# Graph convolution: filtered edge messages gathered, weighted and scatter-added onto nodes

A Trainium2 kernel in Tile, and a series of changes to it. Each change is traced through the code, then its result is given.

Edges are processed in quads of 512 by one software-pipelined loop, in which iteration `i` runs successive stages of neighbouring quads on the tensor, scalar and vector engines. Node features are normalised, projected, split into three bf16 parts and written to `tab`, and each quad gathers its rows with a one-hot matmul over a window of that table. Plain quads sum equal sources inside a chunk and scatter-add into one of four DRAM accumulators, while every few quads are sorted instead and summed on chip into `accT` by `unit_pe` and `unit_evac`. Side work is attached through `at(i, point, fn)` and runs at fixed points of an iteration, in the order "L", "A0", "D0", "D1", "A1", "PE2", "A2", "D2", "S". A final loop adds the accumulators, applies the output layers and writes `out`.

## The inputs

The reference program's inputs, by name, type and shape:

~~~text
x: float32 [6250, 128]
src: int32 [200000]
dst: int32 [200000]
edge_attr_20: float32 [200000, 20]
edge_weight1: float32 [200000, 1]
L0_gnn_W_in: float32 [128, 128]
L0_gnn_W_f1: float32 [20, 128]
L0_gnn_b_f1: float32 [128]
L0_gnn_W_f2: float32 [128, 128]
L0_gnn_b_f2: float32 [128]
L0_gnn_W_o1: float32 [128, 128]
L0_gnn_b_o1: float32 [128]
L0_gnn_W_o2: float32 [128, 128]
L0_gnn_b_o2: float32 [128]
~~~

## The kernel

This version passes the check below. Parts that the changes do not touch are left out, as marked.

~~~python
from contextlib import ExitStack
import concourse.bass as bass
import concourse.tile as tile
from concourse import mybir
from concourse._compat import with_exitstack
F32 = mybir.dt.float32
BF16 = mybir.dt.bfloat16
I32 = mybir.dt.int32
I16 = mybir.dt.int16
F16 = mybir.dt.float16
AF = mybir.ActivationFunctionType
ALU = mybir.AluOpType
AX = mybir.AxisListType
PSUM = bass.MemoryType.PSUM
DRAM = bass.MemoryType.DRAM
SP = mybir.EngineType.SP
EPS = 1e-5
P = 128
SC = 1024
SEG = 512
GRP = 16
CAP = 32
OVC = 64
SLOTS = GRP * CAP + OVC
MP0 = 5
MPGAPS = (3, 2, 3)
MPEND = 4
RND = 6
RKQ = 8
PW = 386
PREP_GAP = 9
TAIL_AHEAD = 5
WIN = 42
NR = 3 * WIN
NACC = 4
EARLY_N = 256
@with_exitstack
def tile_gnn(ctx: ExitStack, tc: tile.TileContext, x, fB, cT, srcT, srcr, dstr, win_, wf1, wf2, bias, bo1c, wo1,
             wo2, consts, ident, out, n_edges):
    nc = tc.nc
    N = out.shape[0]
    NP = x.shape[0]
    NB, RB, BE = fB.shape
    EP = NB * BE
    KF = 6 * RB
    K1 = KF + 3
    FE = RB * BE // P
    NSC = EP // SC
    HALF = NSC // 2
    spread = big(NSC)
    NCH = -(-n_edges // P)
    NQ = -(-NCH // 4)
    NPT = NP // P
    groups = node_groups(NP)
    tgroups = [(g * 512, min(4, (NP - g * 512) // P)) for g in range(-(-NP // 512))]
    NG = len(groups)
    caps = base_caps(NP, NSC)
    ACC_R = NP + P
    ZR = 10 if ACC_R % 10 == 0 else 1
    K1_END, K2_END, K3_END = 2, 8, 140
    Z2, Z3 = [0,0,1,1,2,2,3,3,4,4], [5+2*j for j in range(10)]
    CE = min(128, EP // P)
    GN = NP // GRP
    mpq = sorted_quads(NQ)
    mpi = {q: n for n, q in enumerate(mpq)}
    plain = {q: n for n, q in enumerate(q for q in range(NQ) if q not in mpi)}
    scat = [0] * (NQ + 12)
    for q in range(NQ):
        if q not in mpi:
            scat[q + 3] += min(4, NCH - 4 * q)
    for q in mpq[1::2]:
        scat[q + 9] += 1
    RET = max(120, sum(scat) - 64)
    ret_at = min(i for i in range(len(scat)) if sum(scat[:i + 1]) >= RET)
    cp = ctx.enter_context(tc.tile_pool(name="cp", bufs=1))
    dp = ctx.enter_context(tc.tile_pool(name="dp", bufs=1, space=DRAM))
    edge = ctx.enter_context(ExitStack())
    ld = edge.enter_context(tc.tile_pool(name="ld", bufs=3))
    wk = edge.enter_context(tc.tile_pool(name="wk", bufs=2))
    sp_ = edge.enter_context(tc.tile_pool(name="sp", bufs=5))
    ps = edge.enter_context(tc.tile_pool(name="ps", bufs=2, space=PSUM))
    accs = []
    for k in range(NACC):
        a_ = dp.tile([ACC_R, P], F32, name=f"acc{k}")
        accs.append(a_)
    tab = dp.tile([NP * 3, P], BF16, name="tab")
    reld = dp.tile([NSC, SC], BF16, name="reld")
    src16 = dp.tile([NSC, SC], I16, name="src16")
    fsd = dp.tile([NB, 6, RB * BE], BF16, name="fsd")
    dropd = dp.tile([P, EP // P], BF16, name="dropd")
    con = cp.tile([P, 16], F32, name="con")
# ... lines 92 to 94 left out
    idt = cp.tile([P, P], F32, name="idt")
    x_sb = cp.tile([P, NPT, P], F32, name="x_sb")
    win_sb = cp.tile([P, P], F32, name="win_sb")
    w1f = wk.tile([K1, P], F32, tag="a", name="w1f")
    w2 = cp.tile([P, P], F32, name="w2")
    bf = cp.tile([3, P], F32, name="bf")
    bo2b = cp.tile([P, P], F32, name="bo2b")
    bo1_sb = cp.tile([P, 1], F32, name="bo1_sb")
    nbo1 = cp.tile([P, 1], F32, name="nbo1")
    srcT_sb = cp.tile([P, EP // P], I16, name="srcT_sb")
    cT_sb = cp.tile([P, EP // P], F32, name="cT_sb")
    wo1_sb = cp.tile([P, P], F32, name="wo1_sb")
    wo2_sb = cp.tile([P, P], F32, name="wo2_sb")
    accT = cp.tile([P, NP], F32, name="accT")
    zero = accT[:, :ACC_R // ZR]
    iot = cp.tile([P, SLOTS], F16, name="iot")
    tri = cp.tile([P, P], BF16, name="tri")
    onesb = cp.tile([P, P], BF16, name="onesb")
    onesf = cp.tile([P, P], F32, name="onesf")
    thr = cp.tile([P, GRP - 1], F32, name="thr")
    ge = cp.tile([P, 4 * RKQ, GRP + 1], BF16, name="ge")
    dropT = cp.tile([P, EP // P], BF16, name="dropT")
    mos = []
    for i in range(2):
        mo_ = cp.tile([P, 132], F32, name=f"mo{i}")
        mos.append(mo_)
    rowid = con[:, 0:1]
    wgt = con[:, 1:2]
# ... lines 123 to 126 left out
    def zero_piece(eng, k, j, parts=1):
        v = accs[k].rearrange("(p t) f -> p (t f)", p=P).rearrange("p (r e) -> r p e", r=ZR)
        w = ACC_R // ZR // parts
        for h in range(parts):
            eng.dma_start(v[j][:, h * w:(h + 1) * w], zero[:, :w])
    def xt_load(g):
        o, T = groups[g]
        nc.sync.dma_start(x_sb[:, o // P:o // P + T], x[o:o + T * P, :].rearrange("(t p) f -> p t f", p=P))
    pst = {}
    def prep_stat(g):
        o, T = groups[g]
        bn = wk.tile([P, 4, 6], F32, tag="bn", name="bn", bufs=1)
        mv = wk.tile([P, 4, 2], F32, tag="mv", name="mv", bufs=1)
# ... lines 140 to 143 left out
        var = wk.tile([P, 4], F32, tag="var", name="var", bufs=1)
        nc.vector.tensor_scalar(var[:, :T], mv[:, :T, 1], EPS, None, op0=ALU.add)
        pst[g] = {"mv": mv, "var": var}
    def prep_rs0(g):
        T = groups[g][1]
        r0 = wk.tile([P, 4], F32, tag="r0", name="r0", bufs=1)
        nc.scalar.activation(r0[:, :T], pst[g]["var"][:, :T], AF.Ln)
        nc.scalar.activation(r0[:, :T], r0[:, :T], AF.Exp, scale=-0.5)
        pst[g]["r0"] = r0
    def prep_norm(g):
        o, T = groups[g]
        rs = wk.tile([P, 4], F32, tag="rs", name="rs", bufs=1)
# ... lines 156 to 160 left out
        xn = wk.tile([P, 4, P], F32, tag="rm", name="xn", bufs=1)
# ... lines 162 to 165 left out
    def prep_tp(g):
        T = groups[g][1]
        hps = ps.tile([P, 4, P], F32, tag="B", name="hps", bufs=4)
        for t in range(T):
            nc.tensor.transpose(hps[:, t, :], pst[g]["xn"][:, t, :], idt)
        pst[g]["hps"] = hps
    def prep_relu(g):
        T = groups[g][1]
        h = wk.tile([P, 4, P], F32, tag="h", name="h", bufs=1)
        nc.scalar.activation(h[:, :T], pst[g]["hps"][:, :T], AF.Relu)
        pst[g]["h"] = h
    def prep_mm(g):
        T = groups[g][1]
        xps = ps.tile([P, 4, P], F32, tag="B", name="xps", bufs=4)
        for t in range(T):
            nc.tensor.matmul(xps[:, t, :], pst[g]["h"][:, t, :], win_sb, start=True, stop=True)
        pst[g]["xs"] = xps
    def prep_x1(g):
        T = groups[g][1]
        x3 = wk.tile([P, 4, 3, P], BF16, tag="x3", name="x3", bufs=1)
        nc.scalar.copy(x3[:, :T, 0], pst[g]["xs"][:, :T])
        pst[g]["x3"] = x3
    def prep_rm(g):
        T = groups[g][1]
        rm = wk.tile([P, 4, P], F32, tag="rm", name="rm", bufs=1)
        nc.vector.tensor_tensor(rm[:, :T], pst[g]["xs"][:, :T], pst[g]["x3"][:, :T, 0], op=ALU.subtract)
        pst[g]["rm"] = rm
    def prep_x2(g):
        T = groups[g][1]
        nc.scalar.copy(pst[g]["x3"][:, :T, 1], pst[g]["rm"][:, :T])
    def prep_x3(g):
        o, T = groups[g]
        w = T * P
        x3 = pst[g]["x3"]
        nc.vector.tensor_tensor(x3[:, :T, 2], pst[g]["rm"][:, :T], x3[:, :T, 1], op=ALU.subtract)
        tab_write(g)
    def tab_write(g):
        o, T = groups[g]
        nc.sync.dma_start(tab[o * 3:(o + T * P) * 3, :].rearrange("(t p k) f -> p t k f", t=T, k=3),
                          pst[g]["x3"][:, :T])
        del pst[g]
    def fb_load(b):
        t_ = ld.tile([P, FE], F32, tag="fb", name="fb", bufs=2)
        nc.sync.dma_start(t_, fB[b].rearrange("r e -> (r e)").rearrange("(p e) -> p e", p=P))
        fst[b] = {"f": t_}
    def fb_1(b):
        f3 = wk.tile([P, 3, FE], BF16, tag="f3", name="f3", bufs=2)
        nc.scalar.copy(f3[:, 0], fst[b]["f"])
        fst[b]["f3"] = f3
    def fb_2(b):
        fr = wk.tile([P, FE], F32, tag="fr", name="fr", bufs=1)
        nc.vector.tensor_tensor(fr, fst[b]["f"], fst[b]["f3"][:, 0], op=ALU.subtract)
        fst[b]["fr"] = fr
    def fb_3(b):
        nc.scalar.copy(fst[b]["f3"][:, 1], fst[b]["fr"])
    def fb_4(b):
        f3 = fst[b]["f3"]
        nc.vector.tensor_tensor(f3[:, 2], fst[b]["fr"], f3[:, 1], op=ALU.subtract)
        v = fsd[b].rearrange("g (p e) -> p g e", p=P)
        nc.sync.dma_start(v[:, 0:3], f3[:, 0:1].to_broadcast([P, 3, FE]))
        nc.sync.dma_start(v[:, 3:5], f3[:, 1:2].to_broadcast([P, 2, FE]))
        nc.sync.dma_start(v[:, 5:6], f3[:, 2:3])
        del fst[b]
    def load_sc(s):
        n = min(SC, NQ * SEG - s * SC)
        pp, hh, nh = s % HALF, s // HALF, n // SEG
        top = caps[s]
        ft = fts[s % len(fts)]
        b, o = s * SC // BE, s * SC % BE
        nc.sync.dma_start(ft[:KF, :n], fsd[b].rearrange("g (r e) -> (g r) e", r=RB)[:, o:o + n])
        sb = ld.tile([P, SC], I16, tag="sb", name="sb")
        nc.sync.dma_start(sb[:, :n], src16[s:s + 1, :n].to_broadcast([P, n]))
        rb = ld.tile([NR, SC], BF16, tag="rb", name="rb")
        nc.sync.dma_start(rb[:, :n], reld[s:s + 1, :n].to_broadcast([NR, n]))
        wn = ld.tile([NR, 2, P], BF16, tag="wn", name="wn")
        _, regs = nc.values_load_multi_w_load_instructions(
            base_i[pp:pp + 1, hh, 0:nh], engines=[SP], min_val=0, max_val=top,
            skip_runtime_bounds_check_because="clamped on the chip to [0, top]")
        for j in range(nh):
            nc.sync.dma_start(wn[:, j, :], tab[bass.ds(regs[j] * 3, NR), :])
        loads[s] = (ft, sb, rb, wn)
    def s1_pe(q):
        ft = loads[q // 2][0]
        j = q % 2
        z = ps.tile([P, 512], F32, tag="A", name="z", bufs=4)
        nc.tensor.matmul(z, ws, ft[:K1, j * SEG:(j + 1) * SEG], start=True, stop=True)
        st.setdefault(q, {})["z"] = z
    def s1_exp(q):
        e = wk.tile([P, 512], F32, tag="e", name="e")
        nc.scalar.activation(e, st[q]["z"], AF.Abs)
        nc.scalar.activation(e, e, AF.Exp, scale=-1.0)
        st[q]["e"] = e
    def s1_ln(q):
        e = st[q]["e"]
        nc.scalar.activation(e, e, AF.Ln, bias=half, scale=0.5)
        st[q]["l"] = e
    def s1_oh(q):
        rb = loads[q // 2][2]
        j = q % 2
        oh = wk.tile([NR, 512], BF16, tag="oh", name="oh")
        nc.vector.tensor_scalar(oh, rb[:, j * SEG:(j + 1) * SEG], rowid[:NR], None, op0=ALU.is_equal)
        st[q]["oh"] = oh
    def s1_eq(q):
# ... lines 269 to 272 left out
        eq = wk.tile([P, 4, P], F32, tag="eq", name="eq")
# ... lines 274 to 276 left out
    def s1_guard(q):
        a = wk.tile([P, 512], F32, tag="a", name="a")
        nc.vector.scalar_tensor_tensor(a, st[q]["z"], 0.0, st[q]["l"], op0=ALU.max, op1=ALU.add)
        st[q]["a"] = a
    def nchunks(q):
        return min(4, NCH - 4 * q)
    def s2_pe_x(q):
        wn = loads[q // 2][3]
        j = q % 2
        xg = ps.tile([P, 4, P], F32, tag="A", name="xg", bufs=4)
        for c in range(4):
            nc.tensor.matmul(xg[:, c, :], st[q]["oh"][:, c * P:(c + 1) * P], wn[:, j, :], start=True, stop=True)
        st[q]["xg"] = xg
    def s2_pe_w(q):
        W = ps.tile([P, 4, P], F32, tag="A", name="W", bufs=4)
        nc.tensor.matmul(W.rearrange("p c f -> p (c f)"), ones3, b2rep.rearrange("k c f -> k (c f)"),
                         start=True, stop=False)
        for c in range(4):
            nc.tensor.matmul(W[:, c, :], st[q]["a"][:, c * P:(c + 1) * P], w2, start=False, stop=(c == 3))
        st[q]["W"] = W
    def s2_copy(q):
        xc = wk.tile([P, 4, P], F32, tag="xc", name="xc")
        for c in range(4):
            nc.scalar.mul(xc[:, c, :], st[q]["xg"][:, c, :], cT_sb[:, 4 * q + c:4 * q + c + 1])
        st[q]["xc"] = xc
    def s2_m(q):
        m = part_new(q) if q in mpi else ms[plain[q] % 2]
        nc.vector.tensor_tensor(m[:, :, :P], st[q]["W"], st[q]["xc"], op=ALU.mult)
        st[q]["m"] = m
    def s3_pe(q):
# ... lines 307 to 310 left out
        for h in range(2):
            pp = ps.tile([P, 2, 256], F32, tag="B", name="pp", bufs=4)
# ... lines 313 to 316 left out
    def s3_copy(q, h):
        if q in mpi:
            return
        if h == 0:
            st[q]["s"] = sp_.tile([P, 4, 132], F32, tag="s", name="s")
        nc.scalar.copy(st[q]["s"][:, 2 * h:2 * h + 2, :129], st[q]["p"][h][:, :, :129])
    def s3_idx(q):
# ... lines 324 to 326 left out
        jf = sp_.tile([P, 4], F32, tag="jf", name="jf")
        if late.get("jg") != q // 8:
            late["jg"] = q // 8
            late["jd"] = sp_.tile([P, 32], F32, tag="jd", name="jd", bufs=2)
# ... lines 331 to 334 left out
        ji = sp_.tile([P, 4], I32, tag="ji", name="ji")
# ... lines 336 to 349 left out
    def scatter(s, ji):
        k = acc_of(sc_n[0])
        sc_n[0] += 1
        nc.gpsimd.indirect_dma_start(out=accs[k][:, :], out_offset=bass.IndirectOffsetOnAxis(ap=ji, axis=0), in_=s,
                                     in_offset=None, compute_op=ALU.add)
    rk = {}
    mp = {}
    def quad_cols(t, q, d, n):
        v = t[:, 4 * q:4 * (q + d * (n - 1)) + 4]
        return v if n == 1 else bass.AP(v.tensor, v.offset, [v.ap[0], [4 * d, n], [1, 4]])
    def rank_group(r):
        qs = mpq[RKQ * r:RKQ * r + RKQ]
        nc4 = 4 * len(qs)
        srcf = wk.tile([P, 4 * RKQ], F32, tag="srcf", name="srcf", bufs=1)
# ... lines 364 to 370 left out
        G = wk.tile([P, 4 * RKQ, GRP], BF16, tag="G", name="G", bufs=1)
        nc.vector.tensor_tensor(G[:, :nc4], ge[:, :nc4, :GRP], ge[:, :nc4, 1:], op=ALU.subtract)
        cnt = wk.tile([P, 4 * RKQ], F32, tag="cnt", name="cnt", bufs=1)
        nc.vector.tensor_reduce(cnt[:, :nc4], ge[:, :nc4, 1:GRP], axis=AX.X, op=ALU.add)
        loc = wk.tile([P, 4 * RKQ], F32, tag="loc", name="loc", bufs=1)
        nc.vector.scalar_tensor_tensor(loc[:, :nc4], cnt[:, :nc4], float(-GN), srcf, op0=ALU.mult, op1=ALU.add)
        ext = wk.tile([P, 4 * RKQ, 2], BF16, tag="ext", name="ext")
# ... lines 378 to 380 left out
    def before_me(ps_t, src, w):
        n = src.shape[1]
        nc.tensor.matmul(ps_t, tri, src, start=True, stop=False)
        o = ps_t.rearrange("p (j c) -> p j c", c=4 * w)
        v = src.rearrange("p (j c) -> p j c", c=4 * w)
        for k in range(1, 4):
            nc.tensor.matmul(o[:, :, k * w:], onesb, v[:, :, :(4 - k) * w], start=False, stop=(k == 3))
    def rank_count(r):
        n = rk[r]["n"]
        t = ps.tile([P, 512], F32, tag="B", name="rkp", bufs=4)
        before_me(t[:, :n * GRP], rk[r]["G"].rearrange("p x g -> p (x g)"), GRP)
        rk[r]["ps"] = t
    def rank_own(r):
        n = rk[r]["n"]
        pr = wk.tile([P, 4 * RKQ, GRP], F32, tag="pr", name="pr", bufs=1)[:, :n]
        nc.vector.tensor_tensor(pr, rk[r]["ps"][:, :n * GRP].rearrange("p (x g) -> p x g", g=GRP), rk[r]["G"],
                                op=ALU.mult)
        rank = wk.tile([P, 4 * RKQ], F32, tag="rank", name="rank", bufs=1)[:, :n]
        nc.vector.tensor_reduce(rank, pr, axis=AX.X, op=ALU.add)
        ov = wk.tile([P, 4 * RKQ], BF16, tag="ov", name="ov", bufs=1)[:, :n]
        nc.vector.tensor_scalar(ov, rank, float(CAP), None, op0=ALU.is_ge)
        rk[r]["rank"], rk[r]["ov"] = rank, ov
    def rank_over(r):
        t = ps.tile([P, 512], F32, tag="B", name="rko", bufs=4)
        before_me(t[:, :rk[r]["n"]], rk[r]["ov"], 1)
        rk[r]["po"] = t
    def rank_slot(r):
# ... lines 408 to 410 left out
        a = wk.tile([P, 4 * RKQ], F32, tag="ra", name="ra", bufs=1)[:, :n]
        nc.vector.scalar_tensor_tensor(a, rk[r]["cnt"], float(CAP), rk[r]["rank"], op0=ALU.mult, op1=ALU.add)
        t = wk.tile([P, 4 * RKQ], F32, tag="rt", name="rt", bufs=1)
# ... lines 414 to 418 left out
        pos = wk.tile([P, 4 * RKQ], F32, tag="pos", name="pos")
# ... lines 420 to 424 left out
    def perm_oh(q):
        r, j = divmod(mpi[q], RKQ)
        pm = wk.tile([P, 4, SLOTS], BF16, tag="pm", name="pm")
        for c in range(4):
            nc.vector.tensor_scalar(pm[:, c], iot[:, :SLOTS], rk[r]["pos"][:, 4 * j + c:4 * j + c + 1], None,
                                    op0=ALU.is_equal)
        mp.setdefault(q, {})["pm"] = pm
    def high(t):
        return t.bitcast(BF16)[:, :, 1::2]
    def part_new(q):
        mp.setdefault(q, {})["pt"] = wk.tile([P, 4, PW], F32, tag="pt", name="pt")
        return mp[q]["pt"]
# ... lines 437 to 445 left out
    def permute(q, s):
        t = ps.tile([P, 512], F32, tag="B", name="pq", bufs=4)
        for c in range(4):
            nc.tensor.matmul(t[:, :PW], mp[q]["pm"][:, c, s * P:(s + 1) * P], high(mp[q]["pt"][:, c:c + 1, :PW])[:, 0],
                             start=(c == 0), stop=(c == 3))
        mp[q]["q", s] = t
    def perm_out(q, s):
        a, b = divmod(s, 2)
        if b == 0:
            mp[q]["ms", a] = wk.tile([P, 2, PW], BF16, tag=f"ms{a}", name="mst", bufs=RND + 2 + 2 * a)
        nc.scalar.copy(mp[q]["ms", a][:, b], mp[q].pop(("q", s))[:, :PW])
    def perm_loc(q, a):
        lo = wk.tile([P, 2], F32, tag=f"lo{a}", name="lo", bufs=RND + 2 + 2 * a)
        nc.vector.tensor_scalar(lo, mp[q]["ms", a][:, :, 3 * P], float(GN // 2), None, op0=ALU.add)
        mp[q]["lo", a] = lo
    def over_pe(q):
        h = mpi[q] % 2 * OVC
        t = ps.tile([P, 512], F32, tag="B", name="po", bufs=4)
        o = t[h:h + OVC]
        for c in range(4):
            w = mp[q]["pm"][:, c, GRP * CAP:]
            pt = high(mp[q]["pt"][:, c:c + 1])[:, 0]
            nc.tensor.matmul(o[:, :P + 2], w, pt[:, 2 * P:PW], start=(c == 0), stop=False)
            nc.tensor.matmul(o[:, :P], w, pt[:, P:2 * P], start=False, stop=False)
            nc.tensor.matmul(o[:, :P], w, pt[:, :P], start=False, stop=(c == 3))
        mp[q]["po"] = t
    def over_out(q):
        h = mpi[q] % 2 * OVC
        mo = mos[mpi[q] // 2 % 2]
        nc.scalar.copy(mo[h:h + OVC, :P + 2], mp[q].pop("po")[h:h + OVC, :P + 2])
    def over_idx(q):
        mo = mos[mpi[q] // 2 % 2]
        so = sp_.tile([P, 1], F32, tag="ovs", name="ovs", bufs=2)
        nc.vector.scalar_tensor_tensor(so, mo[:, P + 1:P + 2], float(GN), mo[:, P:P + 1], op0=ALU.mult, op1=ALU.add)
        dg = wk.tile([P, P], F32, tag="dg", name="dg", bufs=1)
        nc.vector.tensor_scalar(dg, idt, so, None, op0=ALU.mult)
        mp[q]["so"], mp[q]["dg"] = so, dg
    def over_row(q):
        t = ps.tile([P, 512], F32, tag="B", name="orow", bufs=4)
        nc.tensor.matmul(t[:, :P], onesf, mp[q]["dg"], start=True, stop=True)
        mp[q]["row"] = t
    def over_eq(q):
        eq = wk.tile([P, P], F32, tag="oeq", name="oeq", bufs=1)
        nc.vector.tensor_scalar(eq, mp[q].pop("row")[:, :P], mp[q]["so"], None, op0=ALU.is_equal)
        mp[q]["eq"] = eq
    def over_sum(q):
        t = ps.tile([P, 512], F32, tag="B", name="osum", bufs=4)
        nc.tensor.matmul(t[:, :P + 3], mp[q]["eq"], mos[mpi[q] // 2 % 2][:, :P + 3], start=True, stop=True)
        mp[q]["sum"] = t
    def over_copy(q):
        s = sp_.tile([P, 132], F32, tag="os", name="os", bufs=2)
        nc.scalar.copy(s[:, :P + 3], mp[q].pop("sum")[:, :P + 3])
        mp[q]["os"] = s
    def over_ji(q):
        s, so = mp[q]["os"], mp[q]["so"]
        jd = sp_.tile([P, 2], F32, tag="ojd", name="ojd", bufs=2)
        nc.vector.tensor_scalar(jd[:, 0:1], so, float(GN // 2), trash, op0=ALU.add, op1=ALU.subtract)
        nc.vector.scalar_tensor_tensor(jd[:, 1:2], s[:, P + 2:P + 3], wgt2, jd[:, 0:1], op0=ALU.is_lt, op1=ALU.mult)
        ji = sp_.tile([P, 1], I32, tag="oji", name="oji", bufs=2)
        nc.vector.tensor_scalar(ji, jd[:, 1:2], trash, None, op0=ALU.add)
        mp[q]["ji"] = ji
    def over_scatter(q):
        scatter(mp[q]["os"][:, :P], mp[q]["ji"][:, 0:1])
    def unit_oh(r, s):
        for q in mpq[r * RND:(r + 1) * RND]:
            so = wk.tile([P, GN], BF16, tag="so", name="so", bufs=RND)
            nc.vector.tensor_scalar(so, iot[:, :GN], mp[q]["lo", s // 2][:, s % 2:s % 2 + 1], None, op0=ALU.is_equal)
            mp[q]["oh"] = so
    un = {}
    def unit_pe(r, s):
        ts = []
        for g in range(4):
            t = ps.tile([P, 512], F32, tag="B", name="un", bufs=4)
            ts.append(t)
        qs = mpq[r * RND:(r + 1) * RND]
        for q in qs:
            for k in range(3):
                for g in range(4):
                    v = slice(g * CAP, (g + 1) * CAP)
                    nc.tensor.matmul(ts[g][:, :GN], mp[q]["ms", s // 2][v, s % 2, k * P:(k + 1) * P], mp[q]["oh"][v],
                                     start=(q == qs[0] and k == 0), stop=(q == qs[-1] and k == 2))
        un[r, s] = ts
    def unit_evac(r, s):
        for g, t in enumerate(un.pop((r, s))):
            o = (4 * s + g) * GN
            v = accT[:, o:o + GN]
            if r == 0:
                nc.vector.tensor_copy(v, t[:, :GN])
            else:
                nc.vector.tensor_tensor(v, t[:, :GN], v, op=ALU.add)
    def s3_scatter(q):
        if q in mpi:
            return
        for c in range(nchunks(q)):
            scatter(st[q]["s"][:, c, :P], st[q]["ji"][:, c:c + 1])
        del st[q]
    idx = {}
    late = {}
    def load_idx(s, lo, hi, tag, **kw):
        dst_sb = wk.tile([HALF, hi - lo], I32, tag=tag, name="dst_sb", **kw)
        nc.sync.dma_start(dst_sb, dstr[s * HALF:(s + 1) * HALF, lo:hi])
        src_i = wk.tile([HALF, hi - lo], I32, tag=tag, name="src_i", **kw)
        nc.sync.dma_start(src_i, srcr[s * HALF:(s + 1) * HALF, lo:hi])
        idx[s, lo] = (dst_sb, src_i)
    def src_cols(a, b):
        t_ = wk.tile([P, b - a], I32, tag="f3", name="srci", bufs=2)
        nc.sync.dma_start(t_, srcT[:, a:b])
        late["srci"] = t_
    def src_narrow(a, b, eng):
        eng.tensor_copy(srcT_sb[:, a:b], late["srci"])
    def src_cast(s, lo, hi, eng, tag, **kw):
        s16 = wk.tile([HALF, hi - lo], I16, tag=tag, name="s16", **kw)
        eng.tensor_copy(s16, idx[s, lo][1])
        nc.sync.dma_start(src16[s * HALF:(s + 1) * HALF, lo:hi], s16)
    with tc.manual_schedule():
# ... lines 561 to 565 left out
        for i in range(3):
            ft_ = cp.tile([P, SC], BF16, name=f"ft{i}")
# ... lines 568 to 582 left out
        base_i = cp.tile([HALF, 2, 2], I32, name="base_i")
        ext = cp.tile([HALF, 6], F32, name="ext")
        onesc = cp.tile([P, 1], F32, name="onesc")
        ones3 = cp.tile([3, P], BF16, name="ones3")
# ... lines 587 to 594 left out
        def split3(dst, src, rows, c0, tag):
            p = wk.tile([rows, 3, P], BF16, tag="e", name=f"{tag}_parts")
            r = wk.tile([rows, P], F32, tag="xc", name=f"{tag}_rem")
# ... lines 598 to 605 left out
        def rel(s, lo, hi, tag, **kw):
            dst_sb = idx[s, lo][0]
            k0, k1 = lo // SEG, hi // SEG
            b_ = base_i[:, s, k0:k1]
            nc.vector.tensor_scalar(b_, dst_sb[:, ::SEG], con[:HALF, 5 + s:6 + s], 0.0, op0=ALU.min, op1=ALU.max)
            rel_f = wk.tile([HALF, hi - lo], F32, tag="f3", name="rel_f", bufs=2)
            nc.vector.tensor_tensor(
                rel_f.rearrange("p (h e) -> p h e", e=SEG), dst_sb.rearrange("p (h e) -> p h e", e=SEG),
                b_.unsqueeze(2).to_broadcast([HALF, k1 - k0, SEG]), op=ALU.subtract)
            rel_b = wk.tile([HALF, hi - lo], BF16, tag=tag, name="rel_b", **kw)
            nc.vector.tensor_scalar(rel_b, rel_f, 255.0, None, op0=ALU.min)
            nc.sync.dma_start(reld[s * HALF:(s + 1) * HALF, lo:hi], rel_b)
            return rel_f
        def rel_ext(k, rel_f):
            nc.vector.tensor_reduce(ext[:, k:k + 1], rel_f, axis=AX.X, op=ALU.max)
            nc.vector.tensor_reduce(ext[:, 3 + k:4 + k], rel_f, axis=AX.X, op=ALU.min)
        prep_stat(0)
        prep_rs0(0)
# ... lines 624 to 632 left out
        prep_x1(0)
        prep_rm(0)
        prep_x2(0)
        prep_x3(0)
        src_cast(0, 0, SC, nc.gpsimd, "pt")
        ws = cp.tile([K1, P], BF16, name="ws")
# ... lines 639 to 641 left out
        b2p = cp.tile([3, P], BF16, name="b2p")
        split3(b2p, bf, 3, 10, "b2")
        b2rep = cp.tile([3, 4, P], BF16, name="b2rep")
# ... lines 645 to 648 left out
        for i in range(2):
            m_ = cp.tile([P, 4, 132], F32, name=f"m{i}")
            nc.vector.tensor_copy(m_[:, :, 128:129], wgt.unsqueeze(1).to_broadcast([P, 4, 1]))
            ms.append(m_)
        for mo_ in mos:
            nc.vector.tensor_copy(mo_[:, P + 2:P + 3], wgt)
        if NQ > 2:
            load_sc(1)
        if NB > 1:
# ... lines 658 to 661 left out
        def at(i, point, fn, *a):
            hooks.setdefault((i, point), []).append((fn, a))
        def run(i, point):
            for fn, a in hooks.pop((i, point), []):
                fn(*a)
        def late_cols():
            nc.sync.dma_start(cT_sb[:, CE:], cT[:, CE:])
        at(1 if spread else 0, "D2", rel_ext, 0, rel0)
        if CE < EP // P:
            at(7, "L", late_cols)
            w = -(-(EP // P - CE) // 2)
            for i, a, b in ((11, CE, CE + w), (13, CE + w, EP // P)):
                at(i, "L", src_cols, a, b)
                at(i + 1, "D2", src_narrow, a, b, nc.vector)
        def half_load(k):
            t_ = wk.tile([HALF, 2, SEG], I32, tag="pm", name="half")
            v = slice(k * SEG, (k + 1) * SEG)
            nc.sync.dma_start(t_[:, 0], dstr[HALF:2 * HALF, v])
            nc.sync.dma_start(t_[:, 1], srcr[HALF:2 * HALF, v])
            idx[1, k * SEG] = (t_[:, 0], t_[:, 1])
        def half_piece(k):
            lo, hi = k * SEG, (k + 1) * SEG
            r = rel(1, lo, hi, "x3", bufs=1)
            src_cast(1, lo, hi, nc.vector, "h", bufs=1)
            rel_ext(1 + k, r)
        for k in range(2):
            at(k + 1 if spread else 0, "L", half_load, k)
            at(2 * k + 3 if spread else 0, "D2", half_piece, k)
        for j in range(ZR):
            at(Z2[j] if spread else 0, "L", zero_piece, nc.sync, 2, j)
        for j in range(ZR):
            at(Z3[j] if spread else 0, "L", zero_piece, nc.sync, 3, j)
        for g in range(1, NG):
            if not spread:
                xt_load(g)
                for fn in (prep_stat, prep_rs0, prep_norm, prep_tp, prep_relu, prep_mm, prep_x1, prep_rm, prep_x2,
                           prep_x3):
                    fn(g)
                continue
            t0 = prep_start(g)
            at(t0 - 3, "L", xt_load, g)
            at(t0 - 1, "D2", prep_stat, g)
            at(t0, "A1", prep_rs0, g)
            at(t0, "D2", prep_norm, g)
            at(t0 + 1, "PE2", prep_tp, g)
            at(t0 + 2, "A0", prep_relu, g)
            at(t0 + 2, "PE2", prep_mm, g)
            at(t0 + 3, "A0", prep_x1, g)
            at(t0 + 3, "D0", prep_rm, g)
            at(t0 + 3, "A2", prep_x2, g)
            at(t0 + 3, "D2", prep_x3, g)
        for b in range(1, NB):
            t0 = 2 if b == 1 else 8 * b - 8
            if b > 1:
                at(max(0, t0 - 3), "L", fb_load, b)
            at(t0, "A1", fb_1, b)
            at(t0, "D2", fb_2, b)
            at(t0 + 1, "A1", fb_3, b)
            at(t0 + 1, "D2", fb_4, b)
        mid = NQ // 6 * 3 if spread else 0
        def late_loads():
            nc.sync.dma_start(bo2b, bias[1:2, :].to_broadcast([P, P]))
            nc.sync.dma_start(bo1_sb, bo1c)
            nc.sync.dma_start(wo1_sb, wo1)
            nc.sync.dma_start(wo2_sb, wo2)
        def late_bias():
            nc.vector.tensor_scalar(nbo1, bo1_sb, -1.0, None, op0=ALU.mult)
            bb = wk.tile([P, 4, P], F32, tag="rm", name="bb", bufs=1)
            nc.vector.tensor_copy(bb[:, 0], bo1_sb.to_broadcast([P, P]))
            bps = ps.tile([P, 4, P], F32, tag="B", name="bps", bufs=4)
            nc.tensor.matmul(bps[:, 0], bb[:, 0], wo2_sb, start=True, stop=True)
            late["bps"] = bps
        def late_add():
            nc.vector.tensor_tensor(bo2b, bo2b, late["bps"][:, 0], op=ALU.add)
        def r0_load(g):
            o, T = tgroups[g]
            t_ = wk.tile([P, 4, P], F32, tag="pm", name="r0t")
            nc.sync.dma_start(t_[:, :T], accs[0][o:o + T * P, :].rearrange("(t p) f -> p t f", p=P))
            pst["r", g] = t_
        def r0_tp(g):
            T = tgroups[g][1]
            tp = ps.tile([P, 4, P], F32, tag="B", name="rtp", bufs=4)
            for t in range(T):
                nc.tensor.transpose(tp[:, t, :], pst["r", g][:, t, :], idt)
            pst["p", g] = tp
        def r0_add(g):
            o, T = tgroups[g]
            v = accT[:, o:o + T * P]
            u = pst["p", g].rearrange("p t f -> p (t f)")[:, :T * P]
            nc.vector.tensor_tensor(v, u, v, op=ALU.add)
        def x_bias(t):
            n = min(4, NPT - t)
            v = x_sb[:, t:t + n]
            nc.vector.tensor_tensor(v, v, bo2b.unsqueeze(1).to_broadcast([P, n, P]),
                                    op=ALU.add)
        at(mid, "L", late_loads)
        at(mid + 6 if spread else 0, "PE2", late_bias)
        at(mid + 7 if spread else 0, "D0", late_add)
        for t in range(0, NPT, 4):
            i = mid + 8 * (t // 4) if spread else 0
            at(min(i + 9, NQ + 1), "D2", x_bias, t)
        for g in range(len(tgroups)):
            i = ret_at + 3 + g
            at(min(i, NQ + 2), "L", r0_load, g)
            at(min(i + 2, NQ + 3), "PE2", r0_tp, g)
            at(min(i + 3, NQ + 4), "D0", r0_add, g)
        for r in range(-(-len(mpq) // RKQ)):
            i = mpq[RKQ * r]
            at(i - 4, "D2", rank_group, r)
            at(i - 3, "PE2", rank_count, r)
            at(i - 2, "D0", rank_own, r)
            at(i - 1, "PE2", rank_over, r)
            at(i, "D0", rank_slot, r)
        for q in mpq:
            at(q + 1, "D2", perm_oh, q)
            at(q + 2, "D2", part_rem, q, 1)
            at(q + 2, "D2", part_rem, q, 2)
            for s in range(4):
                at(q + 3 + s // 2, "PE2", permute, q, s)
                at(q + 4 + s // 2, "A0", perm_out, q, s)
            at(q + 4, "D1", perm_loc, q, 0)
            at(q + 5, "D1", perm_loc, q, 1)
            at(q + 4, "PE2", over_pe, q)
            at(q + 5, "A0", over_out, q)
            if mpi[q] % 2:
                at(q + 5, "D2", over_idx, q)
                at(q + 6, "PE2", over_row, q)
                at(q + 7, "D0", over_eq, q)
                at(q + 8, "PE2", over_sum, q)
                at(q + 9, "A0", over_copy, q)
                at(q + 9, "D1", over_ji, q)
                at(q + 9, "S", over_scatter, q)
        last = mpq[-1]
        for r in range(len(mpq) // RND):
            nxt = [mpq[n] + 2 for n in range(RND * (r + 1), min(RND * (r + 2), len(mpq))) if mpq[n] - mpq[n - 1] == 3]
            for s in range(4):
                k = nxt[s] if nxt else last + 6 + 2 * s
                at(k - 1, "D2", unit_oh, r, s)
                at(k, "PE2", unit_pe, r, s)
                at(k + 1, "D0", unit_evac, r, s)
        s1_pe(0)
        for i in range(max(NQ + 6, last + 14)):
            if i % 2 == 0 and i // 2 + 2 <= (NQ - 1) // 2:
                load_sc(i // 2 + 2)
            run(i, "L")
            run(i, "A0")
            run(i, "D0")
            if 0 <= i - 3 < NQ:
                s3_idx(i - 3)
            if i < NQ:
                s1_oh(i)
            if 0 <= i - 1 < NQ:
                s1_eq(i - 1)
            run(i, "D1")
            if 0 <= i - 1 < NQ:
                s2_pe_x(i - 1)
                s2_pe_w(i - 1)
            if i + 1 < NQ:
                s1_pe(i + 1)
            if i < NQ:
                s1_exp(i)
                s1_ln(i)
            run(i, "A1")
            if 0 <= i - 1 < NQ:
                s2_copy(i - 1)
            if i < NQ:
                s1_guard(i)
            if 0 <= i - 1 < NQ:
                s2_m(i - 1)
            if 0 <= i - 2 < NQ:
                s3_pe(i - 2)
                s3_copy(i - 2, 0)
                s3_copy(i - 2, 1)
            run(i, "PE2")
            run(i, "A2")
            run(i, "D2")
            if 0 <= i - 3 < NQ:
                s3_scatter(i - 3)
            run(i, "S")
        assert not hooks, hooks.keys()
    nc.sync.dma_start(dropd, dropT)
    dmax = cp.tile([P, 1], F32, name="dmax")
    nc.vector.tensor_reduce(dmax, dropT, axis=AX.X, op=ALU.max)
    flagf = cp.tile([HALF, 6], F32, name="flagf")
    nc.vector.tensor_scalar(flagf[:, 0:3], ext[:, 0:3], float(WIN), None, op0=ALU.is_ge)
    nc.vector.tensor_scalar(flagf[:, 3:6], ext[:, 3:6], 0.0, None, op0=ALU.is_lt)
    fps = ps.tile([1, 8], F32, tag="A", name="fps", bufs=4)
    nc.tensor.matmul(fps[:, 0:6], onesc[:HALF], flagf, start=True, stop=True)
    nc.tensor.matmul(fps[:, 6:7], onesc, dmax, start=True, stop=True)
    flag1 = cp.tile([1, 1], F32, name="flag1")
    nc.vector.tensor_reduce(flag1, fps[:, 0:7], axis=AX.X, op=ALU.max)
    flagi = cp.tile([1, 1], I32, name="flagi")
    nc.vector.tensor_scalar(flagi, flag1, 0.0, float(NCH), op0=ALU.is_gt, op1=ALU.mult)
    trips = nc.values_load(flagi, min_val=0, max_val=NCH, skip_runtime_bounds_check_because="0 or the number of chunks")
    with tc.For_i(0, trips, 1) as ci:
        dcol = wk.tile([P, 1], I32, bufs=1, tag="dcol", name="dcol")
        nc.sync.dma_start(dcol, dstr.rearrange("s (e o) -> (s e) o", o=1)[bass.ds(ci * P, P), :])
        rcol = wk.tile([P, 1], BF16, bufs=1, tag="rcol", name="rcol")
        nc.sync.dma_start(rcol, reld.rearrange("s (e o) -> (s e) o", o=1)[bass.ds(ci * P, P), :])
        scol = wk.tile([P, 1], I32, bufs=1, tag="scol", name="scol")
        nc.sync.dma_start(scol, srcr.rearrange("s (e o) -> (s e) o", o=1)[bass.ds(ci * P, P), :])
        ccol = wk.tile([P, 1], F32, bufs=1, tag="ccol", name="ccol")
        nc.sync.dma_start(ccol, cT[:, bass.ds(ci, 1)])
        xcol = wk.tile([P, 1], BF16, bufs=1, tag="xcol", name="xcol")
        nc.sync.dma_start(xcol, dropd[:, bass.ds(ci, 1)])
        sb = wk.tile([P, P], I32, bufs=1, tag="oeq", name="fsb")
        nc.sync.dma_start(sb, srcr.rearrange("s e -> (s e)")[bass.ds(ci * P, P)].unsqueeze(0).to_broadcast([P, P]))
        ft = wk.tile([P, P], BF16, tag="oh", name="fft")
# ... lines 870 to 873 left out
        x3 = wk.tile([P, 3, P], BF16, tag="pt", name="fx3")
# ... lines 875 to 877 left out
        ok = wk.tile([P, 4], F32, bufs=1, tag="ok", name="ok")
# ... lines 879 to 882 left out
        xw = wk.tile([P, P], F32, bufs=1, tag="rm", name="fxw")
        nc.vector.tensor_tensor(xw, x3[:, 0], x3[:, 1], op=ALU.add)
        nc.vector.tensor_tensor(xw, xw, x3[:, 2], op=ALU.add)
        z = ps.tile([P, P], F32, tag="A", name="fz", bufs=4)
        nc.tensor.matmul(z, ws, ft[:K1, :], start=True, stop=True)
        e = wk.tile([P, P], F32, tag="e", name="fe")
# ... lines 889 to 891 left out
        a = wk.tile([P, P], F32, tag="a", name="fa")
        nc.vector.scalar_tensor_tensor(a, z, 0.0, e, op0=ALU.max, op1=ALU.add)
        W = ps.tile([P, P], F32, tag="A", name="fW", bufs=4)
        nc.tensor.matmul(W, ones3, b2rep[:, 0, :], start=True, stop=False)
        nc.tensor.matmul(W, a, w2, start=False, stop=True)
        m = wk.tile([P, 132], F32, tag="xc", name="fm")
        nc.vector.tensor_copy(m[:, 128:129], wgt)
        nc.vector.scalar_tensor_tensor(m[:, :P], W, ok[:, 3:4], xw, op0=ALU.mult, op1=ALU.mult)
        eq = wk.tile([P, P], F32, tag="eq", name="feq")
        nc.vector.tensor_tensor(eq, sb, scol.to_broadcast([P, P]), op=ALU.is_equal)
        pp = ps.tile([P, 132], F32, tag="B", name="fpp", bufs=4)
        nc.tensor.matmul(pp[:, :129], eq, m[:, :129], start=True, stop=True)
        s = wk.tile([P, P], F32, bufs=1, tag="dg", name="fs")
        nc.scalar.copy(s, pp[:, :P])
        dlt = wk.tile([P, 2], F32, bufs=1, tag="dlt", name="dlt")
        nc.vector.tensor_scalar(dlt[:, 0:1], scol, trash, None, op0=ALU.subtract)
        nc.vector.scalar_tensor_tensor(dlt[:, 1:2], pp[:, 128:129], wgt2, dlt[:, 0:1], op0=ALU.is_lt, op1=ALU.mult)
        ji = wk.tile([P, 1], I32, bufs=1, tag="fji", name="fji")
# ... lines 910 to 913 left out
    la = ctx.enter_context(tc.tile_pool(name="la", bufs=TAIL_AHEAD + 2))
    tk = ctx.enter_context(tc.tile_pool(name="tk", bufs=3))
    pt = ctx.enter_context(tc.tile_pool(name="pt", bufs=2, space=PSUM))
    with tc.manual_schedule():
        tl = {}
        TG = len(tgroups)
        def t_load(g, k):
            o, T = tgroups[g]
            t_ = la.tile([P, 4, P], F32, tag=f"a{k}", name="ta_in")
            nc.sync.dma_start(t_[:, :T], accs[k][o:o + T * P, :].rearrange("(t p) f -> p t f", p=P))
            tl.setdefault(g, {})[k] = t_
        def t_sum1(g):
            T = tgroups[g][1]
            a2 = tl[g][2]
            nc.gpsimd.tensor_tensor(a2[:, :T], a2[:, :T], tl[g][3][:, :T], op=ALU.add)
        def t_sum2(g):
            T = tgroups[g][1]
            a1 = tl[g][1]
            eng = nc.vector if g % 2 else nc.gpsimd
            eng.tensor_tensor(a1[:, :T], a1[:, :T], tl[g][2][:, :T], op=ALU.add)
        def t_tp(g):
            tp = pt.tile([P, 4, P], F32, tag="tp", name="tp")
            for t in range(tgroups[g][1]):
                nc.tensor.transpose(tp[:, t, :], tl[g][1][:, t, :], idt)
            tl[g]["tp"] = tp
        def t_cp(g):
            o, w = tgroups[g][0], tgroups[g][1] * P
            oT = tk.tile([P, 512], F32, tag="oT", name="oT")
            nc.vector.tensor_tensor(oT[:, :w], tl[g]["tp"].rearrange("p t f -> p (t f)")[:, :w], accT[:, o:o + w],
                                    op=ALU.add)
            tl[g]["oT"] = oT
        def t_z(g):
            w = tgroups[g][1] * P
            z = pt.tile([P, 512], F32, tag="z", name="tz", bufs=4)
            nc.tensor.matmul(z[:, :w], wo1_sb, tl[g]["oT"][:, :w], start=True, stop=True)
            tl[g]["z"] = z
        def t_ln(g):
            w = tgroups[g][1] * P
            z = tl[g]["z"]
            e = tk.tile([P, 512], F32, tag="e", name="te")
            nc.scalar.activation(e[:, :w], z[:, :w], AF.Abs, bias=bo1_sb)
            nc.scalar.activation(e[:, :w], e[:, :w], AF.Exp, scale=-1.0)
            l = tk.tile([P, 512], F32, tag="l", name="tl")
            nc.scalar.activation(l[:, :w], e[:, :w], AF.Ln, bias=half, scale=0.5)
            tl[g]["l"] = l
        def t_act(g):
            w = tgroups[g][1] * P
            a = tk.tile([P, 512], F32, tag="a", name="ta")
            nc.vector.scalar_tensor_tensor(a[:, :w], tl[g]["z"][:, :w], nbo1, tl[g]["l"][:, :w], op0=ALU.max,
                                           op1=ALU.add)
            tl[g]["act"] = a
        def t_y(g):
            y = pt.tile([P, 4, P], F32, tag="y", name="ty")
            for t in range(tgroups[g][1]):
                nc.tensor.matmul(y[:, t, :], tl[g]["act"][:, t * P:(t + 1) * P], wo2_sb, start=True, stop=True)
            tl[g]["y"] = y
        def t_out(g):
            o, T = tgroups[g]
            w = T * P
            y = tk.tile([P, 4, P], F32, tag="yo", name="yo")
            nc.vector.tensor_tensor(y[:, :T], tl[g]["y"][:, :T], x_sb[:, o // P:o // P + T, :], op=ALU.add)
            full = min(T, max(0, (N - o) // P))
            if full:
                nc.sync.dma_start(out[o:o + full * P, :].rearrange("(t p) f -> p t f", p=P), y[:, :full])
            rest = min(N - o, w) - full * P
            if rest > 0:
                nc.sync.dma_start(out[o + full * P:o + full * P + rest, :], y[:rest, full, :])
            del tl[g]
        for g in range(min(TAIL_AHEAD, TG)):
            for k in (1, 2, 3):
                t_load(g, k)
        for j in range(-1, TG + 4):
# ... lines 986 to 1001 left out
            if 0 <= j - 4 < TG:
                t_out(j - 4)
def sorted_quads(nq):
    qs, q = [], MP0
    while q < nq - MPEND:
        qs.append(q)
        q += MPGAPS[(len(qs) - 1) % len(MPGAPS)]
    return qs[:len(qs) // RND * RND]
def runs(qs):
    out, k = [], 0
    while k < len(qs):
        n, d = 1, qs[k + 1] - qs[k] if k + 1 < len(qs) else 1
        while k + n < len(qs) and qs[k + n] == qs[k] + n * d:
            n += 1
        out.append((k, qs[k], d, n))
        k += n
    return out
def node_groups(n):
    first = min(EARLY_N, n)
    return [(0, first // P)] + [(o, min(2, (n - o) // P)) for o in range(first, n, 256)]
def big(n_sc):
    return n_sc >= 64
def prep_start(g):
    return 6 + PREP_GAP * (g - 1)
def base_caps(n, n_sc):
    groups = node_groups(n)
    caps = []
    for s in range(n_sc):
        ready = n
        if big(n_sc) or s < 2:
            for g in range(1, len(groups)):
                if prep_start(g) + 3 >= 2 * s - 4:
                    ready = groups[g][0]
                    break
        caps.append(ready - WIN)
    return caps
def _layout(inputs):
    import numpy as np
# ... lines 1040 to 1066 left out
    for r in range(6 * rb + 3):
        con[r, 7 + (part[r // rb] if r < 6 * rb else r - 6 * rb)] = 1.0
    for r in range(3):
        con[r, 10 + r] = 1.0
# ... lines 1071 to 1089 left out
def kernel(**inputs):
# ... lines 1091 to 1096 left out
    for name, a in _layout(inputs).items():
        a = np.ascontiguousarray(a)
        arrays[f"in_{name}_dram"] = a
        args.append(nc.dram_tensor(f"in_{name}_dram", a.shape, mybir.dt.from_np(a.dtype), kind="ExternalInput").ap())
    args.append(nc.dram_tensor("out_0_dram", (n_nodes, P), F32, kind="ExternalOutput").ap())
# ... lines 1102 to 1106 left out
~~~

## The check

Each version is built for the chip and then run in the instruction-level simulator with its race detector on. The run must end, and the outputs must be finite and agree with the reference within bounds. A version can fail by a data race (a PSUM bank conflict among them), a semaphore race, a deadlock, NaN or inf, wrong values, a read of memory that it has not written, or a refusal by the build. The simulator fills memory that was never written with NaN and refuses most reads of bytes that still belong to an earlier tile. Tile gives a tile its slot at its first write; tiles of one tag take their slots in the order in which the code first writes them, while other ready work may be reordered; a deadlock over slots is found when the kernel is built.

## Change 1, to the kernel above

~~~diff
--- before.py
+++ after.py
@@ -490,7 +490,7 @@
         mp[q]["eq"] = eq
     def over_sum(q):
         t = ps.tile([P, 512], F32, tag="B", name="osum", bufs=4)
-        nc.tensor.matmul(t[:, :P + 3], mp[q]["eq"], mos[mpi[q] // 2 % 2][:, :P + 3], start=True, stop=True)
+        nc.tensor.matmul(t[:, :132], mp[q]["eq"], mos[mpi[q] // 2 % 2][:, :132], start=True, stop=True)
         mp[q]["sum"] = t
     def over_copy(q):
         s = sp_.tile([P, 132], F32, tag="os", name="os", bufs=2)
~~~

The matmul in `over_sum` now reads and produces 132 columns of the `mos` tile instead of `P + 3`, while `over_copy` still copies `P + 3`. Two things are to be checked: whether every column of `mos` in `[:, :132]` has been written before `over_sum` reads it, and whether the extra column of `t` stays out of everything read from `os`.

Each tile of `mos` is `[P, 132]`, so its columns run from 0 to 131. With `P = 128`, `over_out` writes `mo[h:h + OVC, :P + 2]`, columns 0 to 129, one half of the partitions per quad. The setup loop writes `mo_[:, P + 2:P + 3]`, column 130, from `wgt`. Those ranges fill columns 0 to 130. The new operand `[:, :132]` takes column 131 as well, which lies outside both.

On the output side, `over_copy` still takes `[:, :P + 3]`, so column 131 of `t` stays in PSUM. `over_ji` reads column 130 of `os` and `over_scatter` sends `[:, :P]`. That place holds.

The operand read decides. The first `over_sum` belongs to quad 8, where `mpi[8]` is 1, and reads `mos[0]` in iteration 16. It meets 131 written columns and one that was never written, and the simulator refuses such a read. On a chip the stray column would only form column 131 of `t`, which goes no further, so only the rule of the check is broken.

Verdict: it reads memory that it has not written, or goes out of bounds.

Result: the version read memory that it had not written, or went out of bounds.

~~~text
RuntimeError: Attempt to read data for sbuf tensor mo0_103 (id: 28) accessed memory that's partially uninitialized
~~~

## Change 2, to the kernel above

~~~diff
--- before.py
+++ after.py
@@ -63,13 +63,14 @@
     GN = NP // GRP
     mpq = sorted_quads(NQ)
     mpi = {q: n for n, q in enumerate(mpq)}
+    units = unit_its(mpq)
     plain = {q: n for n, q in enumerate(q for q in range(NQ) if q not in mpi)}
     scat = [0] * (NQ + 12)
     for q in range(NQ):
         if q not in mpi:
             scat[q + 3] += min(4, NCH - 4 * q)
     for q in mpq[1::2]:
-        scat[q + 9] += 1
+        scat[q + 10] += 1
     RET = max(120, sum(scat) - 64)
     ret_at = min(i for i in range(len(scat)) if sum(scat[:i + 1]) >= RET)
     cp = ctx.enter_context(tc.tile_pool(name="cp", bufs=1))
@@ -718,7 +719,8 @@
             at(t0, "D2", fb_2, b)
             at(t0 + 1, "A1", fb_3, b)
             at(t0 + 1, "D2", fb_4, b)
-        mid = NQ // 6 * 3 if spread else 0
+        busy = units | {prep_start(g) + k for g in range(1, NG) for k in range(5)}
+        mid = clear(NQ // 2, busy, 2) - 6 if spread else 0
         def late_loads():
             nc.sync.dma_start(bo2b, bias[1:2, :].to_broadcast([P, P]))
             nc.sync.dma_start(bo1_sb, bo1c)
@@ -760,18 +762,22 @@
         for t in range(0, NPT, 4):
             i = mid + 8 * (t // 4) if spread else 0
             at(min(i + 9, NQ + 1), "D2", x_bias, t)
+        r0_at = 0
         for g in range(len(tgroups)):
-            i = ret_at + 3 + g
-            at(min(i, NQ + 2), "L", r0_load, g)
-            at(min(i + 2, NQ + 3), "PE2", r0_tp, g)
-            at(min(i + 3, NQ + 4), "D0", r0_add, g)
+            i = clear(max(r0_at + 1, ret_at + 5), units)
+            r0_at = i
+            at(i - 2, "L", r0_load, g)
+            at(i, "PE2", r0_tp, g)
+            at(i + 1, "D0", r0_add, g)
         for r in range(-(-len(mpq) // RKQ)):
             i = mpq[RKQ * r]
-            at(i - 4, "D2", rank_group, r)
-            at(i - 3, "PE2", rank_count, r)
-            at(i - 2, "D0", rank_own, r)
-            at(i - 1, "PE2", rank_over, r)
-            at(i, "D0", rank_slot, r)
+            at(i - 5, "D2", rank_group, r)
+            k = clear(i - 4, units)
+            at(k, "PE2", rank_count, r)
+            at(k + 1, "D0", rank_own, r)
+            k = clear(k + 1, units)
+            at(k, "PE2", rank_over, r)
+            at(k + 1, "D0", rank_slot, r)
         for q in mpq:
             at(q + 1, "D2", perm_oh, q)
             at(q + 2, "D2", part_rem, q, 1)
@@ -785,22 +791,23 @@
             at(q + 5, "A0", over_out, q)
             if mpi[q] % 2:
                 at(q + 5, "D2", over_idx, q)
-                at(q + 6, "PE2", over_row, q)
-                at(q + 7, "D0", over_eq, q)
-                at(q + 8, "PE2", over_sum, q)
-                at(q + 9, "A0", over_copy, q)
-                at(q + 9, "D1", over_ji, q)
-                at(q + 9, "S", over_scatter, q)
+                k = clear(q + 6, units)
+                at(k, "PE2", over_row, q)
+                at(k + 1, "D0", over_eq, q)
+                k = clear(q + 8, units)
+                at(k, "PE2", over_sum, q)
+                at(k + 1, "A0", over_copy, q)
+                at(k + 1, "D1", over_ji, q)
+                at(k + 1, "S", over_scatter, q)
         last = mpq[-1]
         for r in range(len(mpq) // RND):
-            nxt = [mpq[n] + 2 for n in range(RND * (r + 1), min(RND * (r + 2), len(mpq))) if mpq[n] - mpq[n - 1] == 3]
-            for s in range(4):
-                k = nxt[s] if nxt else last + 6 + 2 * s
+            for s, k in enumerate(unit_slots(mpq, r)):
                 at(k - 1, "D2", unit_oh, r, s)
                 at(k, "PE2", unit_pe, r, s)
-                at(k + 1, "D0", unit_evac, r, s)
+                at(k + 1, "D1", unit_evac, r, s)
+        r0_end = r0_at
         s1_pe(0)
-        for i in range(max(NQ + 6, last + 14)):
+        for i in range(max(NQ + 6, last + 14, r0_end + 2)):
             if i % 2 == 0 and i // 2 + 2 <= (NQ - 1) // 2:
                 load_sc(i // 2 + 2)
             run(i, "L")
@@ -1007,6 +1014,15 @@
         qs.append(q)
         q += MPGAPS[(len(qs) - 1) % len(MPGAPS)]
     return qs[:len(qs) // RND * RND]
+def unit_slots(qs, r):
+    nxt = [qs[n] + 2 for n in range(RND * (r + 1), min(RND * (r + 2), len(qs))) if qs[n] - qs[n - 1] == 3]
+    return nxt[:4] if nxt else [qs[-1] + 6 + 2 * s for s in range(4)]
+def unit_its(qs):
+    return {i for r in range(len(qs) // RND) for i in unit_slots(qs, r)}
+def clear(i, busy, n=1):
+    while any(i + k in busy for k in range(n)):
+        i += 1
+    return i
 def runs(qs):
     out, k = [], 0
     while k < len(qs):
@@ -1022,7 +1038,8 @@
 def big(n_sc):
     return n_sc >= 64
 def prep_start(g):
-    return 6 + PREP_GAP * (g - 1)
+    busy = unit_its(sorted_quads(4 * PREP_GAP * (g + 8)))
+    return clear(7 + PREP_GAP * (g - 1), busy, 2) - 1
 def base_caps(n, n_sc):
     groups = node_groups(n)
     caps = []
~~~

The change schedules PSUM-using hooks around the `unit_pe` iterations, moves `unit_evac` to "D1", and shifts the rank, overflow, `r0` and prep steps accordingly. Two things are to be checked: whether each tag "B" slot that `unit_pe` needs is freed by work issued ahead of `unit_evac` on the same engine, and whether `rank_slot` writes `pos` before the group's first `perm_oh` reads it.

The four `un` tiles of `unit_pe` need all four tag "B" slots, so every older tile must be read out. The scalar readers `prep_relu`, `prep_x1`, `perm_out`, `over_out` and `over_copy` stand at "A0", `s3_copy` reads `pp` ahead of "PE2", and none of them depends on `unit_evac`. The vector readers `prep_rm`, `late_add`, `r0_add`, `rank_own`, `rank_slot` and `over_eq` all stand at "D0", one iteration after their matmul. `unit_evac` now stands at "D1" of `k + 1`, and the loop calls `run(i, "D0")` first. The Trainium skill ("PSUM — Partial Sum Buffer") gives VectorE a strict FIFO queue, so these readers go ahead of `unit_evac` and the slots come free.

Rank groups start at `mpq[8 * r]`: 5, 26, 48, and so on, which are 5, 10 and 0 modulo 16. Unit iterations 23, 26, 31 and 34 recur every 16. For 26, `clear(22)` stays 22, `clear(23)` gives 24, and `rank_slot` runs in 25. For residue 5 it also lands one iteration before the quad; for residue 0, two before. Group 0 gets iteration 3. `perm_oh` reads `pos` at `q + 1`, "D2", so `pos` is written first.

Verdict: it passes the check.

Result: the version passed the check.

## Change 3, to the kernel above

~~~diff
--- before.py
+++ after.py
@@ -707,7 +707,7 @@
             at(t0 + 2, "A0", prep_relu, g)
             at(t0 + 2, "PE2", prep_mm, g)
             at(t0 + 3, "A0", prep_x1, g)
-            at(t0 + 3, "D0", prep_rm, g)
+            at(t0 + 3, "D1", prep_rm, g)
             at(t0 + 3, "A2", prep_x2, g)
             at(t0 + 3, "D2", prep_x3, g)
         for b in range(1, NB):
@@ -756,7 +756,7 @@
                                     op=ALU.add)
         at(mid, "L", late_loads)
         at(mid + 6 if spread else 0, "PE2", late_bias)
-        at(mid + 7 if spread else 0, "D0", late_add)
+        at(mid + 7 if spread else 0, "D1", late_add)
         for t in range(0, NPT, 4):
             i = mid + 8 * (t // 4) if spread else 0
             at(min(i + 9, NQ + 1), "D2", x_bias, t)
~~~

The change moves the `prep_rm` and `late_add` hooks from point "D0" to point "D1" of their iterations. Two things are to be checked: whether the tag "B" slots of `xps` and `bps` are freed without waiting behind a "D0" `unit_evac` that depends on them, and whether `rm` and `bo2b` are still written before `prep_x2` and `x_bias` read them.

`mpq` begins 5, 8, 10, 13, 16, 18, 21, 24, 26, so round 0 of `unit_pe` stands at iterations 23, 26, 31 and 34. In the spread schedule `prep_start(3)` is 24, which puts `prep_mm(3)` at "PE2" of 26, the iteration of `unit_pe(0, 1)`. The prep hook was registered first, so `xps` holds one of four tag "B" slots. Three `un` tiles take the others, and the fourth needs the slot of `xps`.

`xps` is read by `prep_x1` on the scalar engine and by `prep_rm`, now at "D1" of 27. `unit_evac(0, 1)` is at "D0" of 27, ahead of it on the vector engine, whose queue is strict FIFO by the Trainium skill ("PSUM — Partial Sum Buffer"). `unit_evac` waits for the `stop` matmul of `ts[0]`, which follows the first matmul into the fourth tile. That matmul waits for `prep_rm`, and `prep_rm` waits behind `unit_evac`. The circle is closed.

The data order itself holds: `prep_x2` follows at "A2", and `x_bias` comes at `mid + 9` or later while `late_add` is at `mid + 7`. The slot circle blocks the build.

Verdict: it deadlocks.

Result: the version deadlocked.

~~~text
DeadlockException: Deadlock detected!
Tile un_2440 (needed by I-2444, InstMatmult from kernel.py::525) is waiting for a slot of tag 'B' of pool 'ps' (bufs=4); all of that tag's slots are held by un_2437, un_2438, un_2439, xps_2432.
If the tiles on a line above must be live at the same time, raise bufs= for their tag or give some of them another tag.
  line 1102, in kernel: with tile.TileContext(nc) as tc:
~~~

## Change 4, on top of change 2

~~~diff
--- before.py
+++ after.py
@@ -70,7 +70,7 @@
         if q not in mpi:
             scat[q + 3] += min(4, NCH - 4 * q)
     for q in mpq[1::2]:
-        scat[q + 10] += 1
+        scat[q + 9] += 1
     RET = max(120, sum(scat) - 64)
     ret_at = min(i for i in range(len(scat)) if sum(scat[:i + 1]) >= RET)
     cp = ctx.enter_context(tc.tile_pool(name="cp", bufs=1))
~~~

The change counts each overflow scatter at `q + 9` instead of `q + 10` in `scat`, from which `ret_at` is derived. Two things are to be checked: whether every scatter that `acc_of` sends to `accs[0]` is issued before the first `r0_load` reads it, and whether the first-round `unit_evac` writes its `accT` columns before `r0_add` adds to them.

Moving a count from `q + 10` to `q + 9` leaves `sum(scat)`, and so `RET`, unchanged. No scatter hook moves, so each keeps the running number `sc_n[0]` that `acc_of` receives. Only `ret_at`, the first index where the counts reach `RET`, can fall by one. An overflow scatter really stands at `clear(q + 8, units) + 1`: `q + 9`, or `q + 10` where `q + 8` is a unit iteration, since no two of those are adjacent. A count is early by one iteration at most, so `RET` scatters are issued when `ret_at + 1` ends; `acc_of` is not printed, and is taken here to send no scatter numbered `RET` or above to `accs[0]`. The first `r0_load` stands at `i - 2`, which is `ret_at + 3` or later. It reads `accs[0]` after them.

Round 0 of `unit_pe` stands at 23, 26, 31 and 34, so its `unit_evac` calls, which write `accT` by `tensor_copy`, end at "D1" of 35. `RET` is 120 or more. Through index 29, `scat` counts 18 plain quads, 72 scatters, and overflow entries at 17, 22 and 27: 75 in all. So `ret_at` is at least 30, and `r0_add`, at `ret_at + 6` or later, starts from 36. It adds to columns already written. `clear` still keeps `r0_tp` off the unit iterations.

Verdict: it passes the check.

Result: the version passed the check.

## Change 5, to the kernel above

~~~diff
--- before.py
+++ after.py
@@ -490,17 +490,17 @@
         mp[q]["eq"] = eq
     def over_sum(q):
         t = ps.tile([P, 512], F32, tag="B", name="osum", bufs=4)
-        nc.tensor.matmul(t[:, :P + 3], mp[q]["eq"], mos[mpi[q] // 2 % 2][:, :P + 3], start=True, stop=True)
+        nc.tensor.matmul(t[:, :132], mp[q]["eq"], mos[mpi[q] // 2 % 2][:, :132], start=True, stop=True)
         mp[q]["sum"] = t
     def over_copy(q):
         s = sp_.tile([P, 132], F32, tag="os", name="os", bufs=2)
-        nc.scalar.copy(s[:, :P + 3], mp[q].pop("sum")[:, :P + 3])
+        nc.scalar.copy(s, mp[q].pop("sum")[:, :132])
         mp[q]["os"] = s
     def over_ji(q):
         s, so = mp[q]["os"], mp[q]["so"]
         jd = sp_.tile([P, 2], F32, tag="ojd", name="ojd", bufs=2)
         nc.vector.tensor_scalar(jd[:, 0:1], so, float(GN // 2), trash, op0=ALU.add, op1=ALU.subtract)
-        nc.vector.scalar_tensor_tensor(jd[:, 1:2], s[:, P + 2:P + 3], wgt2, jd[:, 0:1], op0=ALU.is_lt, op1=ALU.mult)
+        nc.vector.scalar_tensor_tensor(jd[:, 1:2], s[:, 131:132], wgt2, jd[:, 0:1], op0=ALU.is_lt, op1=ALU.mult)
         ji = sp_.tile([P, 1], I32, tag="oji", name="oji", bufs=2)
         nc.vector.tensor_scalar(ji, jd[:, 1:2], trash, None, op0=ALU.add)
         mp[q]["ji"] = ji
@@ -651,7 +651,7 @@
             nc.vector.tensor_copy(m_[:, :, 128:129], wgt.unsqueeze(1).to_broadcast([P, 4, 1]))
             ms.append(m_)
         for mo_ in mos:
-            nc.vector.tensor_copy(mo_[:, P + 2:P + 3], wgt)
+            nc.vector.tensor_copy(mo_[:, 131:132], wgt)
         if NQ > 2:
             load_sc(1)
         if NB > 1:
@@ -707,7 +707,7 @@
             at(t0 + 2, "A0", prep_relu, g)
             at(t0 + 2, "PE2", prep_mm, g)
             at(t0 + 3, "A0", prep_x1, g)
-            at(t0 + 3, "D0", prep_rm, g)
+            at(t0 + 3, "D1", prep_rm, g)
             at(t0 + 3, "A2", prep_x2, g)
             at(t0 + 3, "D2", prep_x3, g)
         for b in range(1, NB):
@@ -756,7 +756,7 @@
                                     op=ALU.add)
         at(mid, "L", late_loads)
         at(mid + 6 if spread else 0, "PE2", late_bias)
-        at(mid + 7 if spread else 0, "D0", late_add)
+        at(mid + 7 if spread else 0, "D1", late_add)
         for t in range(0, NPT, 4):
             i = mid + 8 * (t // 4) if spread else 0
             at(min(i + 9, NQ + 1), "D2", x_bias, t)
@@ -764,14 +764,14 @@
             i = ret_at + 3 + g
             at(min(i, NQ + 2), "L", r0_load, g)
             at(min(i + 2, NQ + 3), "PE2", r0_tp, g)
-            at(min(i + 3, NQ + 4), "D0", r0_add, g)
+            at(min(i + 3, NQ + 4), "D1", r0_add, g)
         for r in range(-(-len(mpq) // RKQ)):
             i = mpq[RKQ * r]
             at(i - 4, "D2", rank_group, r)
             at(i - 3, "PE2", rank_count, r)
-            at(i - 2, "D0", rank_own, r)
+            at(i - 2, "D1", rank_own, r)
             at(i - 1, "PE2", rank_over, r)
-            at(i, "D0", rank_slot, r)
+            at(i, "D1", rank_slot, r)
         for q in mpq:
             at(q + 1, "D2", perm_oh, q)
             at(q + 2, "D2", part_rem, q, 1)
@@ -786,7 +786,7 @@
             if mpi[q] % 2:
                 at(q + 5, "D2", over_idx, q)
                 at(q + 6, "PE2", over_row, q)
-                at(q + 7, "D0", over_eq, q)
+                at(q + 7, "D1", over_eq, q)
                 at(q + 8, "PE2", over_sum, q)
                 at(q + 9, "A0", over_copy, q)
                 at(q + 9, "D1", over_ji, q)
~~~

The change moves the `mos` weight column to 131, widens `over_sum` and `over_copy` to 132 columns, and moves six "D0" hooks to "D1". Two things are to be checked: whether `prep_rm`, `rank_own` and the other moved hooks free their tag "B" slots without waiting behind a dependent `unit_evac`, and whether column 130 of `mos` is written before `over_sum` reads it.

`mpq` begins 5, 8, 10, 13, 16, 18, 21, 24, 26. Rank group 1 starts at `mpq[8]`, 26, so `rank_count(1)` stands at "PE2" of 23 and `rank_own(1)` now at "D1" of 24. `unit_pe(0, 0)` stands at `mpq[6] + 2`, also 23, with `unit_evac` at "D0" of 24. The rank hook was registered first, so `rkp` takes one of four tag "B" slots, three `un` tiles take the rest, and the fourth waits for `rkp`.

`rank_own` is the reader that frees `rkp`. By the Trainium skill ("PSUM — Partial Sum Buffer") VectorE is strict FIFO and matmuls run in program order. `unit_evac` is ahead of `rank_own` and waits for the `stop` matmul of `ts[0]`, which lies behind the first matmul into the fourth tile. That matmul waits for `rank_own`. The circle closes at 23, before `prep_rm(3)` could collide at 27, and `load_sc` soon runs out of its three buffers.

Column 130 of `mos` is a second fault: `over_out` ends at 129 and the setup now writes 131, while `over_sum` reads 0 to 131. The simulator would meet that only after a build.

Verdict: it deadlocks.

Result: the version deadlocked.

~~~text
DeadlockException: Deadlock detected!
Tile sb_2166 (needed by I-2167, InstDMACopy from kernel.py::237) is waiting for a slot of tag 'sb' (without tag= or offset=, a tile's tag is its name) of pool 'ld' (bufs=3); all of that tag's slots are held by sb_1597, sb_1730, sb_1883.
Tile un_2065 (needed by I-2069, InstMatmult from kernel.py::525) is waiting for a slot of tag 'B' of pool 'ps' (bufs=4); all of that tag's slots are held by rkp_2057, un_2062, un_2063, un_2064.
If the tiles on a line above must be live at the same time, raise bufs= for their tag or give some of them another tag.
  line 1102, in kernel: with tile.TileContext(nc) as tc:
~~~
